# A change to a kernel

A Trainium2 kernel in raw Bass. Each change is traced through the code before it is run; then its result is given, and at the end why.

## The inputs

From the reference program:

~~~python
kernel_name = 'mk_gps_d1_gnn_r8_78e2d6'
~~~

The reference program's inputs, by name, type and shape:

~~~text
x: float32 [2500, 256]
src: int32 [42500]
dst: int32 [42500]
L0_gnn_W0: float32 [512, 256]
L0_gnn_b0: float32 [256]
L0_gnn_W1: float32 [512, 256]
L0_gnn_b1: float32 [256]
L0_gnn_W2: float32 [512, 256]
L0_gnn_b2: float32 [256]
L0_gnn_Wf: float32 [1024, 256]
L0_gnn_bf: float32 [256]
L0_mix_w_qkv: float32 [256, 768]
L0_mix_b_qkv: float32 [768]
L0_mix_kln_g: float32 [32]
L0_mix_kln_b: float32 [32]
L0_mix_vln_g: float32 [32]
L0_mix_vln_b: float32 [32]
L0_mix_w1: float32 [256, 256]
L0_mix_b1: float32 [256]
L0_mix_w2: float32 [256, 256]
L0_mix_b2: float32 [256]
L0_ffn_Wr: float32 [256, 8]
L0_ffn_br: float32 [8]
L0_ffn_ln_g: float32 [8, 256]
L0_ffn_ln_b: float32 [8, 256]
L0_ffn_W1: float32 [8, 256, 1024]
L0_ffn_b1: float32 [8, 1024]
L0_ffn_W2: float32 [8, 1024, 256]
L0_ffn_b2: float32 [8, 256]
~~~

## The kernel

This version passes the check below. Parts that the changes do not touch are left out, as marked.

~~~python
import contextlib
import numpy as np
import concourse.bass as bass
from concourse import mybir
ALU = mybir.AluOpType
ACT = mybir.ActivationFunctionType
AX_X = mybir.AxisListType.X
F32, F16 = mybir.dt.float32, mybir.dt.float16
I32, U32 = mybir.dt.int32, mybir.dt.uint32
P = 128
N = 2500
D = 256
KD = D // P
NT = (N + P - 1) // P
NP = NT * P
LAST = N - (NT - 1) * P
NC = NP // 512
# ... lines 18 to 35 stand in the diff
H = 1024
KH = H // P
TOPK = 2
# ... lines 39 to 43 left out
AT_B = NT * NP * 2
HALF = KD * NP * 2
def split_memory(mem):
    def view(off, dims, dt):
        size = 4 if dt in (F32, I32, U32) else 2
        n = int(np.prod(dims))
        v = mem[:, off // 2:(off + n * size) // 2]
        if dt != F16:
            v = v.bitcast(dt)
        if len(dims) == 2:
            v = v.rearrange("p (a b) -> p a b", b=dims[1])
        elif len(dims) == 3:
            v = v.rearrange("p (a b c) -> p a b c", b=dims[1], c=dims[2])
        elif len(dims) == 4:
            v = v.rearrange("p (a b c d) -> p a b c d", b=dims[1], c=dims[2], d=dims[3])
        return v
    return view
def build(nc, I, out):
    ctx = contextlib.ExitStack()
    with ctx:
# ... lines 64 to 66 left out
        view = split_memory(mem)
        ps = ctx.enter_context(nc.psum_tensor("ps", [P, 8, 512], F32))
        names = {}
        def S(name):
            if name not in names:
                names[name] = ctx.enter_context(nc.semaphore(name))
            return names[name]
# ... lines 74 to 76 left out
        at = view(0, [NC * NT, 512], F16)
# ... lines 78 to 91 left out
        wf3_hi = view(WR_B + 18432, [KD, D], F16)
        wf3_lo = view(WR_B + 19456, [KD, D], F16)
        w2_hi = view(WR_B + 20480, [KD, D], F16)
        w2_lo = view(WR_B + 21504, [KD, D], F16)
        m1_hi = view(WR_B + 22528, [KD, D], F16)
        m1_lo = view(WR_B + 23552, [KD, D], F16)
# ... lines 98 to 113 stand in the diff
        below = view(C_B + 1024, [P], F32)
        cols = view(C_B + 1536, [P], F32)
# ... lines 116 to 135 stand in the diff
        retb = view(C_B + 2544, [KD], F32)
        nmr = view(C_B + 2560, [NT], F32)
        std = view(C_B + 2640, [NT], F32)
        R_B = C_B + 2720 + 768
# ... lines 140 to 142 left out
        def temp(dims, dt):
            v = view(spot[0], dims, dt)
            spot[0] += -(-int(np.prod(dims)) * (2 if dt == F16 else 4) // 32) * 32
            assert spot[0] <= end[0]
            return v
# ... lines 148 to 153 left out
        wkvc = temp([KD, 512], F32)
        wq = temp([KD, D], F32)
        bkv = temp([512], F32)
        bout = temp([2, D], F32)
        msum = temp([KD, 16], F32)
        bsum = temp([16], F32)
# ... lines 160 to 171 stand in the diff
        wkv_hi = temp([KD, 512], F16)
        spot[0], end[0] = 4 * CHUNK, 5 * CHUNK
        kv_sq = temp([4, 512], F32)
# ... lines 175 to 178 left out
        w1 = temp([KD, D], F32)
        wqT = temp([KD, D + 1], F32)
        bias_kv = temp([512], F32)
        gbkv = temp([4, HC], F32)
        kvm = temp([KD, P], F32)
# ... lines 184 to 191 stand in the diff
                view(EW * e + 8192, [KH, D], F16), view(EW * e + 12288, [KH, D], F16)] for e in range(NE)]
        W1_HI, W1_LO, W2_HI, W2_LO = (i * 2048 for i in range(4))
        EWN = EW // 2
# ... lines 195 to 218 left out
        nblk, cum, cum2, base = small([NE]), small([NE]), small([NE]), small([NE])
# ... lines 220 to 251 left out
        G_BATCH, G_FOLD, G_H1, G_OUT = (8, 4, 4), (8, 4, 4), 4, 4
        OUT_BANK = (2, 3, 5)
        FOLD0 = sum(G_BATCH) * (NT // 4)
# ... lines 255 to 261 stand in the diff
            e.drain().then_inc(S("phase"), 1)
            e.wait_ge(S("phase"), 5 * NBAR_i[e])
        NBAR_i = {}
        def unsorted(e):
            return e.value_load(bad[0:1, 0:1], min_val=0, max_val=1 << 20)
# ... lines 267 to 269 left out
        HALF_LIST = [(wd_hi[:, l], wd_lo[:, l], stg[:, l, 0:2]) for l in range(3)]
# ... lines 271 to 273 left out
        def heads(v, first, n=8):
# ... lines 275 to 278 left out
        def _(sp):
            x = I["x"]
            sp.dma_start(samp_i, I["dsamp"]).then_inc(S("samp_in"), 16)
            sp.dma_start(pair, I["dpair"]).then_inc(S("pair_in"), 16)
            for q, (t0, t1) in enumerate(X_PARTS):
                sp.dma_start(acc[:, t0:t1, :], x[t0 * P:t1 * P, :].rearrange("(t p) d -> p t d", p=P)).then_inc(S(f"x_in{q}"), 16)
            sp.wait_ge(S("pad0"), 1)
            sp.dma_start(acc[0:LAST, NT - 1, :], x[(NT - 1) * P:N, :]).then_inc(S(f"x_in{len(X_PARTS) - 1}"), 16)
            sp.dma_start(wqkv, I["L0_mix_w_qkv"].rearrange("(r p) d -> p r d", p=P)).then_inc(S("wqkv_in"), 16)
            sp.dma_start(w1, I["L0_mix_w1"].rearrange("(r p) d -> p r d", p=P)).then_inc(S("w1_in"), 16)
            for l in range(3):
                sp.dma_start(stg[:, l, 0:4, :], I[f"L0_gnn_W{l}"].rearrange("(r p) d -> p r d", p=P)).then_inc(S("w_in"), 16)
                sp.dma_start(stg[:, l, 4:6, :], I["L0_gnn_Wf"][l * D:(l + 1) * D, :].rearrange("(r p) d -> p r d", p=P)).then_inc(S("w_in"), 16)
            sp.dma_start(stg3, I["L0_gnn_Wf"][3 * D:4 * D, :].rearrange("(r p) d -> p r d", p=P)).then_inc(S("w_in"), 16)
# ... lines 293 to 302 stand in the diff
            sp.dma_start(br, I["L0_ffn_br"].partition_broadcast(P)).then_inc(S("wr_in"), 16)
            for i in range(2 * NE):
                e, w = divmod(i, 2)
                if i < RAW_IN_AT:
                    sp.wait_ge(S("agg"), 2 * NC + -(-(8192 * i + 12288 + 8192) // (AT_B // NC)))
                if i == RAW_IN_AT:
                    sp.wait_ge(S("f3"), NT)
                src = (I["L0_ffn_W1"], I["L0_ffn_W2"])[w][e].rearrange("(k p) n -> p k n", p=P)
                sp.dma_start(ew_raw[i].rearrange("p (k n) -> p k n", k=(KD, KH)[w]), src).then_inc(S(f"ew_in{e}"), 16)
            barrier(sp)
            for q in range(NC):
                sp.wait_ge(S("xn2"), 4 * (q + 1))
                sp.dma_start(xrows[q * 512:(q + 1) * 512, :].rearrange("(t p) d -> p t d", p=P), xn2[:, 4 * q:4 * q + 4, :]).then_inc(S("xrows"), 16)
            sp.wait_ge(S("ew_lo"), 2 * NE)
            sp.dma_start(b2_all, I["L0_ffn_b2"].rearrange("e d -> (e d)").partition_broadcast(P)).then_inc(S("b2_in"), 16)
            barrier(sp)
            barrier(sp)
            for c in range(NC):
                for q, y_ in enumerate((y1, y2)):
                    rows = min(512, N - c * 512)
                    full = rows // P
                    r0 = q * NP + c * 512
                    sp.dma_start(y_[:, 4 * c:4 * c + full, :], yrows[r0:r0 + full * P, :].rearrange("(t p) d -> p t d", p=P)).then_inc(S(f"y_in{c}"), 16)
                    if rows % P:
                        sp.dma_start(y_[0:LAST, NT - 1, :], yrows[r0 + full * P:r0 + rows, :]).then_inc(S(f"y_in{c}"), 16)
            for c in range(NC):
                sp.wait_ge(S("final"), 4 * (c + 1))
                if c < NC - 1:
                    sp.dma_start(out[c * 512:(c + 1) * 512, :].rearrange("(t p) d -> p t d", p=P), acc[:, 4 * c:4 * c + 4, :]).then_inc(S("out"), 16)
            sp.dma_start(out[4 * (NC - 1) * P:(NT - 1) * P, :].rearrange("(t p) d -> p t d", p=P), acc[:, 4 * (NC - 1):NT - 1, :]).then_inc(S("out"), 16)
            sp.dma_start(out[(NT - 1) * P:N, :], acc[0:LAST, NT - 1, :]).then_inc(S("out"), 16)
            sp.wait_ge(S("out"), 16 * (NC + 1))
        @block.gpsimd
        def _(pool):
            pool.memset(ident, 0.0)
            pool.memset(below, 1.0)
            pool.memset(ones, 1.0)
            pool.memset(ones16, 1.0)
            pool.memset(onesq, 1.0)
            pool.memset(kv_n[:, :, D + P:D + P + 1], 1.0)
            pool.memset(kv_n[:, :, D + 2 * P + 1:D + 2 * P + 2], 1.0)
# ... lines 344 to 354 stand in the diff
            bd = blockdiag.rearrange("p (a c) -> p a c", c=HC)
            pool.affine_select(out=bd, in_=bd, compare_op=ALU.is_ge, fill=0.0, base=0,
                               pattern=[[-HC, 4], [0, HC]], channel_multiplier=1).then_inc(S("fill"), 1)
            pool.wait_ge(S("fill"), 2)
            pool.affine_select(out=bd, in_=bd, compare_op=ALU.is_ge, fill=0.0, base=HC - 1,
                               pattern=[[HC, 4], [0, HC]], channel_multiplier=-1)
# ... lines 361 to 370 stand in the diff
            pool.wait_ge(S("xn"), 1)
            pool.tensor_tensor(acc, acc, xn, ALU.add).then_inc(S("acc"), 1)
            pool.wait_ge(S("bias_in"), 16 * BIAS_DMAS)
            pool.tensor_tensor(bout[:, 0], bout[:, 0], bout[:, 1], ALU.add).then_inc(S("acc"), 1)
            pool.wait_ge(S("acc"), 2)
            pool.tensor_tensor(acc, acc, bout[:, 0:1, :].to_broadcast([P, NT, D]), ALU.add).then_inc(S("acc"), 1)
            for b in range(NT // 4):
                pool.wait_ge(S("kn"), b + 1)
                for t in range(4):
                    k3 = kv_n[:, t, 0:256].rearrange("p (h c) -> p h c", c=HC)
                    ins = pool.tensor_tensor(k3, k3, gbkv[:, 0:1, :].to_broadcast([P, HEADS, HC]), ALU.mult)
                ins.then_inc(S("kg"), 1)
                pool.wait_ge(S("kg"), b + 1)
                for t in range(4):
                    k3 = kv_n[:, t, 0:256].rearrange("p (h c) -> p h c", c=HC)
# ... lines 386 to 391 stand in the diff
                    for f in range(2):
                        n = 512 if c < NC - 1 else LASTC
                        pool.wait_ge(S("own"), 2 * NC * l + 2 * c + f + 1)
                        pool.tensor_tensor(tmp_p[:, f, 0:n], tmp_p[:, f, 0:n], has[:, c * 512:c * 512 + n], ALU.mult).then_inc(S("own_has"), 1)
            barrier(pool)
# ... lines 397 to 401 left out
            pool.iota(valid, [[0, 1]], base=0, channel_multiplier=1, allow_small_or_imprecise_dtypes=True).then_inc(S("blk"), 1)
            def gather(b):
                pool.wait_ge(S("e_turned"), b + 1)
                pool.indirect_dma_start(out=x_in[:, b % 2], out_offset=None, in_=xrows,
                                        in_offset=bass.IndirectOffsetOnAxis(ap=x_row[:, b:b + 1], axis=0)).then_inc(S(f"e_x{b % 2}"), 16)
            def scatter(b):
                pool.wait_ge(S("e_out"), b + 3)
                pool.indirect_dma_start(out=yrows, out_offset=bass.IndirectOffsetOnAxis(ap=y_row[:, b:b + 1], axis=0),
                                        in_=y_out[:, b % 2], in_offset=None).then_inc(S(f"e_y{b % 2}"), 16)
# ... lines 411 to 415 left out
            barrier(pool)
# ... lines 417 to 431 left out
            barrier(pool)
        @block.vector
        def _(v):
            steps = [0]
            def step(ins):
                steps[0] += 1
                ins.then_inc(S("v_step"), 1)
# ... lines 439 to 458 stand in the diff
                last = q == len(X_PARTS) - 1
                v.wait_ge(S(f"x_in{q}"), 32 if last else 16)
                for t in range(t0, t1 + last):
# ... lines 462 to 471 left out
            for i, (hi, lo, raw) in enumerate(HALF_LIST[:-1]):
                v.wait_ge(S("w_hi"), i + 1)
                ins = v.scalar_tensor_tensor(lo, raw, WS, hi, ALU.mult, ALU.subtract)
            ins.then_inc(S("w_lo"), 1)
            for i in range(2 * NC):
                k, c = divmod(i, NC)
                v.wait_ge(S("xt_hi"), i + 1)
# ... lines 479 to 495 stand in the diff
                v.tensor_reduce(msum[:, k].rearrange("p (s h) -> p h s", s=2),
                                wqkv[:, k].rearrange("p (h s c) -> p h s c", s=3, c=HC)[:, :, 1:3, :], AX_X, ALU.add)
            step(v.tensor_reduce(bsum, bkv.rearrange("p (s c) -> p s c", c=HC), AX_X, ALU.add))
            v.tensor_scalar(msum, msum, 1.0 / HC, None, ALU.mult)
            step(v.tensor_scalar(bsum, bsum, 1.0 / HC, None, ALU.mult))
# ... lines 501 to 506 left out
            v.tensor_tensor(bias_kv.rearrange("p (s c) -> p s c", c=HC), bkv.rearrange("p (s c) -> p s c", c=HC),
                            bsum.rearrange("p (s o) -> p s o", o=1).to_broadcast([P, 16, HC]), ALU.subtract).then_inc(S("wkvc"), 1)
            hi, lo, raw = HALF_LIST[-1]
            v.wait_ge(S("w_hi"), NSPLIT)
            v.scalar_tensor_tensor(lo, raw, WS, hi, ALU.mult, ALU.subtract).then_inc(S("w_lo"), 1)
            v.wait_ge(S("colsT"), 1)
            step(v.tensor_copy(cols, ps[:, 0, 0:P]))
            v.wait_ge(S("wqT"), 1)
            for G in range(KD):
                v.tensor_copy(wqT[:, G, 0:D], ps[:, 1, G * D:(G + 1) * D])
# ... lines 517 to 539 stand in the diff
                if b:
                    v.wait_ge(S("kn"), b)
                for t in range(4):
                    ins = v.scalar_tensor_tensor(kv_z[:, t], ps[:, t, :], 1.0 / WS, bias_kv, ALU.mult, ALU.add)
# ... lines 544 to 546 left out
                v.tensor_reduce(kst, kv_sq.rearrange("p t (s c) -> p (t s) c", c=HC), AX_X, ALU.add).then_inc(S("kv_var"), 1)
# ... lines 548 to 568 left out
            v.tensor_tensor(kvm, kvt, blockdiag.rearrange("p (o c) -> p o c", o=1).to_broadcast([P, KD, P]), ALU.mult).then_inc(S("kvm"), 1)
# ... lines 570 to 581 left out
            v.tensor_tensor(b1p, ps[:, 1, 0:KD], cols[:, 102:104], ALU.add).then_inc(S("m1_lo"), 1)
            for i in range(2 * NC):
# ... lines 584 to 587 left out
                v.tensor_tensor(h1_lo[:, f, c * 512:(c + 1) * 512], h1f[:, f], h1_hi[:, f, c * 512:(c + 1) * 512], ALU.subtract).then_inc(S("h1_lo"), 1)
            v.wait_ge(S("acc"), 3)
            for t in range(NT):
                if t % 2 == 0:
# ... lines 592 to 631 stand in the diff
            v.sem_inc(S("h_lo"), 4)
            v.sem_inc(S("pre"), 2)
            barrier(v)
            def low_weights(i):
                e, w = divmod(i, 2)
# ... lines 637 to 639 left out
                v.scalar_tensor_tensor(w_e[e][2 * w + 1].rearrange("p k n -> p (k n)"), ew_raw[i], WS,
                                       w_e[e][2 * w].rearrange("p k n -> p (k n)"), ALU.mult, ALU.subtract).then_inc(S("ew_lo"), 1)
# ... lines 642 to 644 left out
            for l in range(3):
                with v.Fori(0, NC) as c:
                    for u in range(4):
# ... lines 648 to 650 left out
                        v.scalar_tensor_tensor(acc[:, bass.ds(t, 1), :], ps[:, BANK[u]:BANK[u] + 1, D:2 * D], 1.0 / WS, acc[:, bass.ds(t, 1), :], ALU.mult, ALU.add).then_inc(S("g_lo"), 1)
# ... lines 652 to 655 left out
                def new_h(c, n):
                    v.wait_ge(S("agg"), NC * l + c + 1)
                    for f in range(2):
                        i = 2 * NC * l + 2 * c + f
                        v.wait_ge(S("h_lo"), i + 3)
                        v.tensor_tensor(tmp_t[:, f:f + 1, 0:n], ps[:, bass.ds(2 * (c % 2) + f, 1), 0:n],
                                        rcnt.rearrange("p (o n) -> p o n", o=1)[:, :, bass.ds(c * 512, n)], ALU.mult).then_inc(S("mean"), 1)
# ... lines 663 to 667 left out
                    for f in range(2):
                        i = 2 * NC * l + 2 * c + f
                        v.wait_ge(S("h_hi"), i + 1)
                        v.scalar_tensor_tensor(ht_lo[:, f, bass.ds(c * 512, n)], tmp_t[:, f, 0:n], 0.0,
                                               ht_hi[:, f, bass.ds(c * 512, n)], ALU.max, ALU.subtract).then_inc(S("h_lo"), 1)
# ... lines 673 to 681 left out
            for t in range(NT + 2):
                if t < NT:
                    v.wait_ge(S("f3"), t + 1)
                    v.scalar_tensor_tensor(acc[:, t], ps[:, BANK[t % 4], 0:D], 1.0 / WS, acc[:, t], ALU.mult, ALU.add).then_inc(S("f3_acc"), 1)
# ... lines 686 to 692 left out
            barrier(v)
            v.wait_ge(S("std"), 2)
            step(v.reciprocal(rstd, std))
            v.scalar_tensor_tensor(nmr, mv[:, :, 0], -1.0, rstd, ALU.mult, ALU.mult).then_inc(S("nmr"), 1)
# ... lines 697 to 737 left out
            src, dst = tot_a, tot_b
            s_ = 1
            while s_ < NT:
                v.tensor_tensor(dst[:, s_:NT], src[:, s_:NT], src[:, 0:NT - s_], ALU.add)
                step(v.tensor_copy(dst[:, 0:s_], src[:, 0:s_]))
                src, dst = dst, src
# ... lines 744 to 859 left out
            barrier(v)
            for t in range(NT):
# ... lines 862 to 865 left out
                v.scalar_tensor_tensor(acc[0:n, t], y2[0:n, t], wgt[0:n, 1, t:t + 1], acc[0:n, t], ALU.mult, ALU.add).then_inc(S("final"), 1)
        @block.scalar
        def _(a):
            a.wait_ge(S("consts"), 1)
            rows = [(I["L0_ffn_b1"].rearrange("e (j p) -> (e j) p", p=P), 0, NE * KH),
# ... lines 871 to 879 left out
            for s_ in range(2):
                a.dma_start(bkv[:, s_ * 256:(s_ + 1) * 256].rearrange("p (h c) -> p h c", c=HC), bq[1 + s_:2 + s_, :, :].to_broadcast([P, HEADS, HC])).then_inc(S("bias_in"), 16)
            for i, n in enumerate(("kln_g", "kln_b", "vln_g", "vln_b")):
                a.dma_start(gbkv[:, i], I[f"L0_mix_{n}"].partition_broadcast(P)).then_inc(S("bias_in"), 16)
            a.dma_start(bout[:, 0], I["L0_gnn_bf"].partition_broadcast(P)).then_inc(S("bias_in"), 16)
            a.dma_start(bout[:, 1], I["L0_mix_b2"].partition_broadcast(P)).then_inc(S("bias_in"), 16)
# ... lines 886 to 888 left out
            for i, (hi, lo, raw) in enumerate(HALF_LIST[:-1]):
                if i < 3:
                    a.wait_ge(S("wd"), i + 1)
                a.activation(hi, raw, ACT.Copy, scale=WS).then_inc(S("w_hi"), 1)
            for i in range(2 * NC):
                k, c = divmod(i, NC)
                a.wait_ge(S("xt"), i + 1)
# ... lines 896 to 908 stand in the diff
                if b:
                    a.wait_ge(S("kv_var"), b)
                a.activation(kv_sq, kv_z, ACT.Square).then_inc(S("kv_sq"), 1)
                if b == 0:
                    a.wait_ge(S("keycols"), 1)
# ... lines 914 to 924 left out
            a.activation(m1_hi, ps[:, 0, :].rearrange("p (k d) -> p k d", k=KD), ACT.Copy, scale=WS).then_inc(S("m1_hi"), 1)
# ... lines 926 to 928 left out
            for i in range(2 * NC):
# ... lines 930 to 935 left out
                a.activation(h1_hi[:, f, c * 512:(c + 1) * 512], h1f[:, f], ACT.Copy).then_inc(S("h1_hi"), 1)
                if f == 1:
                    counts(H10 + G_H1 * c, G_H1)
# ... lines 939 to 954 stand in the diff
                a.wait_ge(S(f"ew_in{e}"), 32)
                if i >= 2:
                    a.wait_ge(S("ew_lo"), i - 1)
                a.activation(w_e[e][2 * w].rearrange("p k n -> p (k n)"), ew_raw[i], ACT.Copy, scale=WS).then_inc(S("ew_hi"), 1)
            for l in range(3):
                with a.Fori(0, NC) as c:
                    for u in range(4):
                        t = 4 * c + u
                        a.wait_ge(S("g"), NT * l + t + 1)
                        a.activation(g_hi[:, bass.ds(t, 1), :], ps[:, BANK[u]:BANK[u] + 1, 0:D], ACT.Copy, scale=1.0 / WS).then_inc(S("g_hi"), 1)
                def new_h(c, n):
                    for f in range(2):
# ... lines 967 to 969 left out
                        a.activation(tmp_p[:, f:f + 1, 0:n], ps[:, bass.ds(4 + 2 * (c % 2) + f, 1), 0:n], ACT.Identity,
                                     bias=cols[:, 96 + 2 * l + f:97 + 2 * l + f], scale=1.0 / WS).then_inc(S("own"), 1)
                    for f in range(2):
                        i = 2 * NC * l + 2 * c + f
                        a.wait_ge(S("pre"), i + 3)
                        a.activation(ht_hi[:, f, bass.ds(c * 512, n)], tmp_t[:, f, 0:n], ACT.Relu).then_inc(S("h_hi"), 1)
# ... lines 976 to 984 left out
            barrier(a)
# ... lines 986 to 990 left out
            for h in range(NT // 2):
# ... lines 992 to 999 left out
                a.activation(yT[:, h % 2], ps[:, h % 2, :].rearrange("p (k n) -> p k n", n=P), ACT.Copy).then_inc(S("yT_in"), 1)
# ... lines 1001 to 1007 left out
            a.sem_inc(S("e_gelu"), 2)
            barrier(a)
            a.preload_act_table(ACT.Gelu)
            def gelu(b, u):
# ... lines 1012 to 1020 left out
                a.activation(h_hi[:, u], hf[:, u], ACT.Copy).then_inc(S("e_hi"), 1)
# ... lines 1022 to 1027 left out
            a.nop()
            barrier(a)
        @block.tensor
        def _(pe):
            def three(out_, w_hi, w_lo, x_hi, x_lo, first, last):
# ... lines 1033 to 1051 stand in the diff
                if i >= 4:
                    pe.wait_ge(S("xt_lo"), i - 3)
                for q in range(4):
                    ins = pe.transpose(ps[:, X_BANK[i % 4], q * P:(q + 1) * P], xn[:, 4 * c + q, k * P:(k + 1) * P], ident)
# ... lines 1056 to 1058 left out
            pe.wait_ge(S("widx"), 1)
            pe.transpose(ps[:, 0, 0:P], stack, ident).then_inc(S("colsT"), 1)
            pe.wait_ge(S("wkvc"), 1)
            pe.wait_ge(S("bad"), 1)
            for G in range(KD):
                for k in range(KD):
# ... lines 1065 to 1086 stand in the diff
            pe.wait_ge(S("xt_lo"), 2 * NC)
            pe.wait_ge(S("w_lo"), 2)
            def keys_values(b):
# ... lines 1090 to 1097 left out
            for b in range(NT // 4 + 1):
                if b < NT // 4:
                    g0 = sum(G_BATCH) * b
# ... lines 1101 to 1103 left out
                if b:
                    pe.wait_ge(S("k_ready"), b)
                    pe.wait_ge(S("keycols"), 1)
                    for t in range(4):
                        n = P if 4 * (b - 1) + t < NT - 1 else LAST
                        first, last = b == 1 and t == 0, b == NT // 4 and t == 3
# ... lines 1110 to 1144 left out
            for t in range(NT):
                if t >= 3:
                    pe.wait_ge(S("mix_acc"), t - 2)
                for k in range(KD):
                    n = slice(t * P, (t + 1) * P)
                    ins = three(ps[:, OUT_BANK[t % 3], 0:D], h1_hi[:, k, n], h1_lo[:, k, n], w2_hi[:, k], w2_lo[:, k], k == 0, k == KD - 1)
                ins.then_inc(S("mix_out"), 1)
                if t % 2:
                    sums(OUT0 + G_OUT * (t // 2), G_OUT)
# ... lines 1154 to 1181 stand in the diff
            barrier(pe)
            for l in range(3):
                with pe.Fori(0, NC) as c:
# ... lines 1185 to 1229 left out
            barrier(pe)
# ... lines 1231 to 1309 left out
def lay_out(inputs):
    arrays = {k: np.ascontiguousarray(v) for k, v in inputs.items() if k not in ("src", "dst")}
    src, dst = np.asarray(inputs["src"]), np.asarray(inputs["dst"])
# ... lines 1313 to 1330 left out
~~~

## The check

Each version is built for the chip and then run in the instruction-level simulator with its race detector on. The run must end, and the outputs must be finite and agree with the reference within bounds. A version can fail by a data race, a semaphore race, a deadlock, NaN or inf, wrong values, a read of memory that it has not written, or a refusal by the build. The simulator fills memory that was never written with NaN and refuses most reads of bytes that still belong to an earlier tile.

## Change 1, to the kernel above

~~~diff
--- before.py
+++ after.py
@@ -18,18 +18,21 @@
 LASTC = N - (NC - 1) * 512
 E_ALL = 42500
 NOWHERE = 4095
-GW = 16
+GW = 4
 NG = NP // GW
-GB = NG // 2
 STEP = 16
-WIN = 3 * P
+WIN = P
 NWIN = 2688
 NS = NWIN // P
 EC = (E_ALL + P - 1) // P
 KEYS = NT * GW
-PASSES = (E_ALL + WIN - 1) // WIN
-GC = 512 // GW
+UNIT = 4
+NU = NG // UNIT
+UC = 512 // (UNIT * GW)
 SETS = 4
+BG = SETS * UNIT
+EA = STEP * NWIN // P
+EA_ROWS = EA // STEP
 HEADS = 8
 HC = D // HEADS
 NE = 8
@@ -98,16 +101,12 @@
         RC_B = WR_B + 24576
         rcnt = view(RC_B, [NP], F32)
         has = view(RC_B + 10240, [NP], F16)
-        src_hot = view(RC_B, [SETS // 2, P, 6], F16)
-        key_hot = view(RC_B + SETS * 768, [SETS, 3, KEYS], F16)
-        iota_key = view(RC_B + SETS * 2688, [KEYS], F16)
-        iota_p = view(RC_B + SETS * 2688 + 640, [P, 6], F16)
-        key_now = view(RC_B + SETS * 2688 + 640 + 1536, [3, SETS], F32)
-        lo_now = view(RC_B + SETS * 2688 + 640 + 1536 + SETS * 12, [SETS // 2, 6], F16)
-        assert SETS * 2688 + 640 + 1536 + SETS * 18 <= 15360
+        src_hot = [view(RC_B + 4096 * i, [BG // 2, P, 2], F16) for i in range(2)]
+        key_hot = [view(RC_B + 8192 + 2560 * i, [BG // 2, KEYS, 2], F16) for i in range(2)]
+        iota_p = view(RC_B + 13312, [P, 2], F16)
+        iota_key = view(RC_B + 13824, [KEYS, 2], F16)
         C_B = RC_B + 15360
-        cols_t = view(C_B + 2720 + 768, [6, NG], F32)
-        key_t, lo_t = cols_t[:, 0:3], cols_t[:, 3:6]
+        key_t, lo_t = (view(C_B + 2720 + 768 + 2 * NG * i, [NG], F16) for i in range(2))
         R_B0 = C_B + 2720
         ident = view(C_B, [P], F32)
         ones = view(C_B + 512, [P], F32)
@@ -116,20 +115,15 @@
         ones16 = view(C_B + 2048, [2], F16)
         mv = view(C_B + 2112, [NT, 2], F32)
         rstd = view(C_B + 2304, [NT], F32)
-        grp = view(C_B + 2400, [2], F32)
-        cnts = view(C_B + 2416, [4], F32)
-        excess = view(C_B + 2432, [2], F32)
         viol = view(C_B + 2440, [1], F32)
-        widx = view(C_B + 2448, [2], U32)
         bad = view(C_B + 2456, [1], I32)
         eps = view(C_B + 2464, [1], F32)
         iota8 = view(C_B + 2496, [NE], F32)
         onesq = view(R_B0, [P], F16)
-        any_s, any_d = view(AT_B + 2 * HALF, [WIN], I32), view(AT_B + 2 * HALF + 1536, [WIN], I32)
-        any_k, any_lo = view(AT_B + 2 * HALF + 3072, [WIN], F32), view(AT_B + 2 * HALF + 4608, [WIN], F32)
-        any_a, any_b, any_c = (view(AT_B + 2 * HALF + 6144 + 3072 * i, [2, WIN], F32) for i in range(3))
-        any_i = view(AT_B + 2 * HALF + 15360, [WIN], I32)
-        ident16 = view(AT_B + 2 * HALF + 17408, [P], F16)
+        ANY_B = AT_B + 2 * HALF
+        any_s, any_d = view(ANY_B, [EA], I32), view(ANY_B + 1344, [EA], I32)
+        any_sf, any_df, any_now = (view(ANY_B + 2688 + 1344 * i, [EA], F32) for i in range(3))
+        iota_any, any_src, any_dst = (view(ANY_B + 6720 + 1024 * i, [512], F16) for i in range(3))
         blockdiag = view(R_B0 + 256, [P], F32)
         onecol = view(C_B + 2528, [1], F32)
         b1p = view(C_B + 2536, [KD], F32)
@@ -160,12 +154,19 @@
         stack = temp([P], F32)
         samp_i = temp([NS], I32)
         samp = temp([NS], F32)
-        lt = temp([NS, NG + 2], F16)
-        bounds = temp([NG + 2], F16)
+        samp_p, samp_c = temp([NS], I32), temp([NS], I32)
+        part, chunk = temp([NS], F32), temp([NS], F32)
+        lt = temp([NS, P + 2], F16)
+        bounds = temp([P + 2], F16)
+        chunk_is, chunk_lt = temp([NS, NC], F16), temp([NS, NC], F32)
+        iota_c, before, before16 = temp([NC], F32), temp([NC], F32), temp([NC], F16)
+        gbase = temp([NC], F32)
+        cnts, excess, over = temp([2, NC], F32), temp([NC], F32), temp([1], F32)
+        widx = temp([NC], U32)
         pair = temp([EC + 1], I32)
         cmp = temp([EC], F32)
-        win_s = temp([2, WIN], I32)
-        win_d = temp([2, WIN], I32)
+        win_s = temp([NC, WIN], I32)
+        win_d = temp([NC, WIN], I32)
         spot[0], end[0] = 3 * CHUNK, 4 * CHUNK
         kv_z = temp([4, 512], F32)
         kv_n = temp([4, 514], F32)
@@ -184,8 +185,8 @@
         sk = temp([KD], F32)
         kst = temp([4, 16], F32)
         kst2 = temp([4, 16], F32)
-        ka, kb, kc, klo = (view(i * 3072, [2, WIN], F32) for i in range(4))
-        ki = view(4 * 3072, [2, WIN], I32)
+        ki = view(0, [NC, WIN], I32)
+        ka, kc, klo = (view(2560 * (i + 1), [NC, WIN], F32) for i in range(3))
         st6 = view(R_B, [NT, 6], F32)
         EW = 16384
         w_e = [[view(EW * e, [KD, H], F16), view(EW * e + 4096, [KD, H], F16),
@@ -255,7 +256,7 @@
         H10 = FOLD0 + sum(G_FOLD)
         OUT0 = H10 + G_H1 * NC
         LAST0 = OUT0 + G_OUT * (NT // 2)
-        assert H10 == 3 * GC and OUT0 % SETS == 0 and LAST0 < NG
+        assert H10 == 3 * UC and OUT0 % SETS == 0 and LAST0 < NU
         BANK = (2, 3, 0, 1)
         def barrier(e):
             NBAR_i[e] = NBAR_i.get(e, 0) + 1
@@ -293,10 +294,11 @@
             sp.dma_start(stgw2, I["L0_mix_w2"].rearrange("(r p) d -> p r d", p=P)).then_inc(S("w_in"), 16)
             barrier(sp)
             with sp.If(unsorted(sp) > 0):
-                with sp.Fori(0, PASSES) as q:
-                    sp.wait_ge(S("any_read"), q + 1)
-                    for tab, dst in ((I["srcw"], any_s), (I["dstw"], any_d)):
-                        sp.dma_start(dst[0:GB], tab[bass.ds(q * (WIN // STEP), 1), :].to_broadcast([GB, WIN])).then_inc(S("any_in"), 16)
+                for tab, dst in ((I["srcw"], any_s), (I["dstw"], any_d)):
+                    rows = tab.rearrange("(p r) w -> p r w", r=EA_ROWS)
+                    for o in range(0, EA, WIN):
+                        n = min(WIN, EA - o)
+                        sp.dma_start(dst[:, o:o + n], rows[:, o // STEP, 0:n]).then_inc(S("any_in"), 16)
             sp.nop()
             barrier(sp)
             sp.dma_start(wr, I["L0_ffn_Wr"].rearrange("(k p) e -> p k e", p=P)).then_inc(S("wr_in"), 16)
@@ -344,11 +346,12 @@
             pool.memset(blockdiag, 1.0 / N)
             pool.memset(stack, 0.0)
             pool.memset(eps, EPS).then_inc(S("fill"), 1)
-            pool.iota(bounds, [[GW, NG + 2]], base=0, channel_multiplier=0, allow_small_or_imprecise_dtypes=True)
-            pool.iota(iota_key, [[1, KEYS]], base=1, channel_multiplier=0, allow_small_or_imprecise_dtypes=True)
-            pool.iota(iota_p, [[1, P], [0, 6]], base=0, channel_multiplier=0, allow_small_or_imprecise_dtypes=True)
+            pool.iota(bounds, [[1, P + 2]], base=0, channel_multiplier=0, allow_small_or_imprecise_dtypes=True)
+            pool.iota(iota_c, [[1, NC]], base=0, channel_multiplier=0, allow_small_or_imprecise_dtypes=True)
+            pool.iota(gbase, [[512, NC]], base=0, channel_multiplier=GW, allow_small_or_imprecise_dtypes=True)
+            pool.iota(iota_key, [[1, NT], [32, GW], [0, 2]], base=0, channel_multiplier=0, allow_small_or_imprecise_dtypes=True)
+            pool.iota(iota_p, [[1, P], [0, 2]], base=0, channel_multiplier=0, allow_small_or_imprecise_dtypes=True)
             pool.iota(iota8, [[1, NE]], base=0, channel_multiplier=0, allow_small_or_imprecise_dtypes=True)
-            pool.iota(grp, [[-GW * GB, 2]], base=0, channel_multiplier=-GW, allow_small_or_imprecise_dtypes=True)
             pool.wait_ge(S("fill"), 1)
             pool.affine_select(out=ident, in_=ident, compare_op=ALU.not_equal, fill=1.0, base=0,
                                pattern=[[-1, P]], channel_multiplier=1)
@@ -361,10 +364,10 @@
             pool.affine_select(out=below, in_=below, compare_op=ALU.is_gt, fill=0.0, base=0,
                                pattern=[[1, P]], channel_multiplier=-1).then_inc(S("consts"), 1)
             pool.wait_ge(S("widx"), 1)
-            for b in range(2):
+            for b in range(NC):
                 for tab, dst in ((I["srcw"], win_s), (I["dstw"], win_d)):
-                    pool.indirect_dma_start(out=dst[0:GB, b, :], out_offset=None, in_=tab,
-                                            in_offset=bass.IndirectOffsetOnAxis(ap=widx[0:GB, b:b + 1], axis=0)).then_inc(S("win_in"), 16)
+                    pool.indirect_dma_start(out=dst[:, b, :], out_offset=None, in_=tab,
+                                            in_offset=bass.IndirectOffsetOnAxis(ap=widx[:, b:b + 1], axis=0)).then_inc(S("win_in"), 16)
             pool.wait_ge(S("w_in"), 128)
             for l in range(3):
                 pool.tensor_tensor(stg[:, l, 0:2], stg[:, l, 0:2], stg[:, l, 2:4], ALU.subtract).then_inc(S("wd"), 1)
@@ -386,6 +389,7 @@
                     ins = pool.tensor_tensor(k3, k3, gbkv[:, 1:2, :].to_broadcast([P, HEADS, HC]), ALU.add)
                 ins.then_inc(S("k_ready"), 1)
             barrier(pool)
+            pool.iota(iota_any, [[1, 512]], base=0, channel_multiplier=0, allow_small_or_imprecise_dtypes=True).then_inc(S("any_iota"), 1)
             barrier(pool)
             with pool.Fori(0, 3) as l:
                 for c in range(NC):
@@ -439,20 +443,32 @@
                 v.wait_ge(S("v_step"), steps[0])
             v.memset(acc[:, NT - 1, :], 0.0).then_inc(S("pad0"), 1)
             v.wait_ge(S("samp_in"), 16)
-            step(v.tensor_copy(samp, samp_i))
+            v.tensor_scalar(samp_p, samp_i, 2, P - 1, ALU.logical_shift_right, ALU.bitwise_and)
+            step(v.tensor_scalar(samp_c, samp_i, 9, None, ALU.logical_shift_right))
+            v.tensor_copy(part, samp_p)
+            step(v.tensor_copy(chunk, samp_c))
             v.wait_ge(S("consts"), 1)
-            for c in range(NS):
-                ins = v.tensor_scalar(lt[:, c, :], bounds, samp[:, c:c + 1], None, ALU.is_gt)
-            ins.then_inc(S("lt"), 1)
+            def across(row, n):
+                return row.rearrange("p (o n) -> p o n", o=1).to_broadcast([P, NS, n])
+            def each(col, n):
+                return col.rearrange("p (s o) -> p s o", o=1).to_broadcast([P, NS, n])
+            step(v.tensor_tensor(chunk_lt, across(iota_c, NC), each(chunk, NC), ALU.is_gt))
+            v.tensor_tensor(chunk_is, across(iota_c, NC), each(chunk, NC), ALU.is_equal)
+            step(v.tensor_reduce(before, chunk_lt.rearrange("p s c -> p c s"), AX_X, ALU.add))
+            v.tensor_copy(before16, before)
+            v.tensor_tensor(lt, across(bounds, P + 2), each(part, P + 2), ALU.is_gt).then_inc(S("lt"), 1)
+            v.tensor_scalar(iota_key, iota_key, 1.0 / 32, None, ALU.mult)
             v.wait_ge(S("pair_in"), 16)
             step(v.tensor_tensor(cmp, pair[:, 0:EC], pair[:, 1:EC + 1], ALU.is_gt))
             step(v.tensor_reduce(viol, cmp, AX_X, ALU.add))
             v.wait_ge(S("counted"), 1)
-            step(v.tensor_copy(cnts[0:GB, :], ps[0:GB, 0, 0:4]))
-            step(v.tensor_scalar(cnts[0:GB, 0:2], cnts[0:GB, 0:2], -1.0, 0.0, ALU.add, ALU.max))
-            v.tensor_copy(widx[0:GB, :], cnts[0:GB, 0:2]).then_inc(S("widx"), 1)
-            step(v.tensor_tensor(excess[0:GB, :], cnts[0:GB, 2:4], cnts[0:GB, 0:2], ALU.subtract))
-            v.tensor_scalar(excess[0:GB, :], excess[0:GB, :], float(WIN // STEP), None, ALU.is_gt).then_inc(S("excess"), 1)
+            step(v.tensor_copy(cnts, ps[:, 0, 0:2 * NC].rearrange("p (q c) -> p q c", q=2)))
+            step(v.tensor_scalar(cnts[:, 0], cnts[:, 0], -1.0, 0.0, ALU.add, ALU.max))
+            v.tensor_copy(widx, cnts[:, 0]).then_inc(S("widx"), 1)
+            step(v.tensor_tensor(excess, cnts[:, 1], cnts[:, 0], ALU.subtract))
+            step(v.tensor_scalar(excess, excess, float(WIN // STEP), None, ALU.is_gt))
+            step(v.tensor_reduce(over, excess, AX_X, ALU.add))
+            v.tensor_tensor(viol, viol, over, ALU.add).then_inc(S("excess"), 1)
             v.wait_ge(S("badsum"), 1)
             v.tensor_copy(bad[0:1, :], ps[0:1, 1, 0:1]).then_inc(S("bad"), 1)
             for q, (t0, t1) in enumerate(X_PARTS):
@@ -479,17 +495,11 @@
                 v.tensor_tensor(ht_lo[:, k, c * 512:(c + 1) * 512], ps[:, X_BANK[i % 4], :],
                                 ht_hi[:, k, c * 512:(c + 1) * 512], ALU.subtract).then_inc(S("xt_lo"), 1)
             v.wait_ge(S("w_lo"), 1)
-            v.wait_ge(S("win_in"), 64)
-            g = slice(0, GB)
-            v.tensor_scalar(ki[g], win_s[g], 7, 4, ALU.logical_shift_right, ALU.logical_shift_left)
-            for b in range(2):
-                v.tensor_scalar(ka[g, b], win_d[g, b], grp[g, b:b + 1], None, ALU.add)
-            step(v.tensor_scalar(win_s[g], win_s[g], 127, None, ALU.bitwise_and))
-            v.tensor_scalar(kb[g], ka[g], 0.0, None, ALU.is_ge)
-            v.tensor_copy(klo[g], win_s[g])
-            step(v.tensor_tensor(kc[g], ki[g], ka[g], ALU.add))
-            step(v.scalar_tensor_tensor(ka[g], ka[g], float(GW), kb[g], ALU.is_lt, ALU.mult))
-            v.scalar_tensor_tensor(kc[g], kc[g], 1.0, ka[g], ALU.add, ALU.mult).then_inc(S("keys"), 1)
+            v.wait_ge(S("win_in"), 2 * 16 * NC)
+            v.tensor_scalar(ki, win_s, 31 * P, None, ALU.bitwise_and)
+            step(v.tensor_tensor(ka, win_d, gbase.rearrange("p (c o) -> p c o", o=1).to_broadcast([P, NC, WIN]), ALU.subtract))
+            v.scalar_tensor_tensor(kc, ka, 32.0 * P, ki, ALU.mult, ALU.add)
+            v.tensor_tensor(klo, win_s, ki, ALU.subtract).then_inc(S("keys"), 1)
             v.wait_ge(S("wqkv_in"), 16)
             v.wait_ge(S("bias_in"), 16 * BIAS_DMAS)
             for k in range(KD):
@@ -517,23 +527,20 @@
                 ins = v.tensor_copy(wqT[:, G, D:D + 1], cols[:, 104 + G:105 + G])
             ins.then_inc(S("wqT_in"), 1)
             v.wait_ge(S("keysT"), 1)
-            v.tensor_copy(key_t, ps[:, 4, 0:3 * NG].rearrange("p (j g) -> p j g", j=3))
-            v.tensor_copy(lo_t, ps[:, 5, 0:3 * NG].rearrange("p (j g) -> p j g", j=3)).then_inc(S("keycols"), 1)
+            v.tensor_scalar(key_t[:, 0:512], ps[:, 4, :], 1.0 / (32 * P), None, ALU.mult)
+            v.tensor_scalar(key_t[:, 512:NG], ps[:, 6, 0:P], 1.0 / (32 * P), None, ALU.mult)
+            v.tensor_copy(lo_t[:, 0:512], ps[:, 5, :])
+            v.tensor_copy(lo_t[:, 512:NG], ps[:, 6, P:2 * P]).then_inc(S("keycols"), 1)
             v.wait_ge(S("keycols"), 1)
-            def hots(g0, n):
-                with v.Fori(0, n // SETS) as k:
-                    v.wait_ge(S("hot"), SETS * k + g0 + 1)
-                    cols = bass.ds(SETS * k + g0, SETS)
-                    v.tensor_copy(key_now, key_t[:, :, cols])
-                    v.tensor_copy(lo_now.rearrange("p a (u j) -> p j (a u)", j=3), lo_t[:, :, cols]).then_inc(S("cols_now"), 1)
-                    v.wait_ge(S("cols_now"), k + (g0 // SETS + 1))
-                    for u in range(SETS):
-                        if u % 2 == 0:
-                            v.wait_ge(S("grp_sum"), SETS * k + (g0 + u + 2))
-                            v.tensor_tensor(src_hot[:, u // 2], iota_p, lo_now[:, u // 2:u // 2 + 1, :].to_broadcast([P, P, 6]), ALU.is_equal)
-                        for j in range(3):
-                            ins = v.tensor_scalar(key_hot[:, u, j, :], iota_key, key_now[:, j, u:u + 1], None, ALU.is_equal)
-                        ins.then_inc(S("hot"), 1)
+            def hots(u0, n):
+                for b in range(u0 // SETS, (u0 + n) // SETS):
+                    if b >= 2:
+                        v.wait_ge(S("grp_sum"), SETS * (b - 1))
+                    lo_b, key_b = (t[:, BG * b:BG * (b + 1)].rearrange("p (k o j) -> p k o j", o=1, j=2) for t in (lo_t, key_t))
+                    v.tensor_tensor(src_hot[b % 2], iota_p.rearrange("p (o n) j -> p o n j", o=1).to_broadcast([P, BG // 2, P, 2]),
+                                    lo_b.to_broadcast([P, BG // 2, P, 2]), ALU.is_equal)
+                    v.tensor_tensor(key_hot[b % 2], iota_key.rearrange("p (o n) j -> p o n j", o=1).to_broadcast([P, BG // 2, KEYS, 2]),
+                                    key_b.to_broadcast([P, BG // 2, KEYS, 2]), ALU.is_equal).then_inc(S("hot"), 1)
             for b in range(NT // 4):
                 g0 = sum(G_BATCH) * b
                 v.wait_ge(S("kv"), b + 1)
@@ -592,40 +599,28 @@
                     hots(OUT0 + G_OUT * (t // 2), G_OUT)
                 v.wait_ge(S("mix_out"), t + 1)
                 v.scalar_tensor_tensor(acc[:, t], ps[:, OUT_BANK[t % 3], 0:D], 1.0 / WS, acc[:, t], ALU.mult, ALU.add).then_inc(S("mix_acc"), 1)
-            hots(LAST0, NG - LAST0)
+            hots(LAST0, NU - LAST0)
             barrier(v)
             with v.If(unsorted(v) > 0):
-                v.memset(at, 0.0)
-                v.tensor_copy(ident16, ident).then_inc(S("any_zero"), 1)
-                v.sem_inc(S("any_read"), 1)
+                v.wait_ge(S("any_iota"), 1)
+                v.wait_ge(S("any_in"), 6 * 16)
+                v.tensor_copy(any_sf, any_s)
+                v.tensor_copy(any_df, any_d).then_inc(S("any_step"), 1)
+                v.sem_inc(S("any_sum"), 1)
                 v.sem_inc(S("any_out"), 1)
-                with v.Fori(0, PASSES) as q:
-                    v.wait_ge(S("any_in"), 32 * (q + 1))
-                    v.wait_ge(S("any_out"), NG * q + 1)
-                    v.tensor_scalar(any_i[g], any_s[g], 7, 4, ALU.logical_shift_right, ALU.logical_shift_left)
-                    for b in range(2):
-                        v.tensor_scalar(any_a[g, b], any_d[g], grp[g, b:b + 1], None, ALU.add)
-                    v.tensor_scalar(any_s[g], any_s[g], 127, None, ALU.bitwise_and).then_inc(S("any_step"), 1)
-                    v.wait_ge(S("any_step"), 4 * q + 1)
-                    v.tensor_copy(any_k[g], any_i[g])
-                    v.tensor_copy(any_lo[g], any_s[g]).then_inc(S("any_read"), 1)
-                    v.tensor_scalar(any_b[g], any_a[g], 0.0, None, ALU.is_ge).then_inc(S("any_step"), 1)
-                    v.wait_ge(S("any_step"), 4 * q + 2)
-                    v.tensor_tensor(any_c[g], any_a[g], any_k[g].rearrange("p (o w) -> p o w", o=1).to_broadcast([GB, 2, WIN]), ALU.add).then_inc(S("any_step"), 1)
-                    v.wait_ge(S("any_step"), 4 * q + 3)
-                    v.scalar_tensor_tensor(any_a[g], any_a[g], float(GW), any_b[g], ALU.is_lt, ALU.mult).then_inc(S("any_step"), 1)
-                    v.wait_ge(S("any_step"), 4 * q + 4)
-                    v.scalar_tensor_tensor(any_c[g], any_c[g], 1.0, any_a[g], ALU.add, ALU.mult).then_inc(S("any_keys"), 1)
-                    v.wait_ge(S("any_keysT"), q + 1)
-                    v.tensor_copy(key_t, ps[:, 4, 0:3 * NG].rearrange("p (j g) -> p j g", j=3))
-                    v.tensor_copy(lo_t, ps[:, 5, 0:3 * NG].rearrange("p (j g) -> p j g", j=3)).then_inc(S("any_cols"), 1)
-                    with v.Fori(0, NG) as gi:
-                        v.wait_ge(S("any_cols"), q + 1)
-                        v.wait_ge(S("any_out"), NG * q + gi + 1)
-                        for j in range(3):
-                            v.tensor_scalar(src_hot[:, 0, :, j], iota_p[:, :, 0], lo_t[:, j, bass.ds(gi, 1)], None, ALU.is_equal)
-                            ins = v.tensor_scalar(key_hot[:, 0, j, :], iota_key, key_t[:, j, bass.ds(gi, 1)], None, ALU.is_equal)
-                        ins.then_inc(S("any_hot"), 1)
+                v.wait_ge(S("any_step"), 1)
+                with v.Fori(0, NC) as c:
+                    v.tensor_copy(any_now, any_sf).then_inc(S("any_step"), 1)
+                    with v.Fori(0, NC) as k:
+                        with v.Fori(0, EA) as e:
+                            v.wait_ge(S("any_step"), (NC + 1) * c + k + 2)
+                            v.wait_ge(S("any_sum"), (NC * EA) * c + EA * k + e + 1)
+                            v.tensor_scalar(any_src, iota_any, any_now[:, bass.ds(e, 1)], None, ALU.is_equal)
+                            v.tensor_scalar(any_dst, iota_any, any_df[:, bass.ds(e, 1)], None, ALU.is_equal).then_inc(S("any_hot"), 1)
+                        v.wait_ge(S("any_sum"), (NC * EA) * c + EA * k + EA + 1)
+                        v.tensor_copy(at[:, bass.ds(NT * c + 4 * k, 4), :], ps[:, 0:4, :]).then_inc(S("any_out"), 1)
+                        v.tensor_scalar(any_now, any_now, -512.0, None, ALU.add).then_inc(S("any_step"), 1)
+                    v.tensor_scalar(any_df, any_df, -512.0, None, ALU.add)
             v.nop()
             v.sem_inc(S("g_lo"), 4)
             v.sem_inc(S("f3_acc"), 4)
@@ -896,13 +891,12 @@
                 a.activation(ht_hi[:, k, c * 512:(c + 1) * 512], ps[:, X_BANK[i % 4], :], ACT.Copy).then_inc(S("xt_hi"), 1)
             a.wait_ge(S("wkvc"), 1)
             a.activation(HALF_LIST[-1][0], HALF_LIST[-1][2], ACT.Copy, scale=WS).then_inc(S("w_hi"), 1)
-            def counts(g0, n):
-                c = g0 // GC
-                with a.Fori(0, n // SETS) as k:
-                    for u in range(SETS):
-                        a.wait_ge(S("grp_sum"), SETS * k + (g0 + u + 1 + SETS))
-                        a.activation(at[:, c * NT:(c + 1) * NT, bass.ds(GW * SETS * k + GW * (g0 + u - c * GC), GW)],
-                                     ps[:, 6 + u % 2, 0:KEYS].rearrange("p (s d) -> p s d", d=GW), ACT.Copy).then_inc(S("grp_free"), 1)
+            def counts(u0, n):
+                for u in range(u0, u0 + n):
+                    c, o = u // UC, UNIT * GW * (u % UC)
+                    a.wait_ge(S("grp_sum"), u + 1)
+                    a.activation(at[:, c * NT:(c + 1) * NT, o:o + UNIT * GW].rearrange("p s (g d) -> p s g d", d=GW),
+                                 ps[:, 6 + u % 2, 0:UNIT * KEYS].rearrange("p (g s d) -> p s g d", g=UNIT, d=GW), ACT.Copy).then_inc(S("grp_free"), 1)
             for b in range(NT // 4):
                 g0 = sum(G_BATCH) * b
                 a.wait_ge(S("kv_z"), b + 1)
@@ -939,16 +933,8 @@
             a.wait_ge(S("h1_lo"), 2 * NC)
             for i in range(NT // 2):
                 counts(OUT0 + G_OUT * i, G_OUT)
-            counts(LAST0, NG - LAST0)
+            counts(LAST0, NU - LAST0)
             barrier(a)
-            with a.If(unsorted(a) > 0):
-                with a.Fori(0, PASSES) as q:
-                    for c in range(NC):
-                        with a.Fori(0, GC) as gi:
-                            a.wait_ge(S("any_sum"), NG * q + GC * c + gi + 1)
-                            a.activation(at[:, c * NT:(c + 1) * NT, bass.ds(GW * gi, GW)], ps[:, 0, 0:KEYS].rearrange("p (s d) -> p s d", d=GW),
-                                         ACT.Copy).then_inc(S("any_out"), 1)
-            a.nop()
             barrier(a)
             def high_weights(i):
                 e, w = divmod(i, 2)
@@ -1033,19 +1019,15 @@
                 pe.matmul(out_, w_hi, x_hi, start=first, stop=False)
                 pe.matmul(out_, w_hi, x_lo, start=False, stop=False)
                 return pe.matmul(out_, w_lo, x_hi, start=False, stop=last)
-            pe.sem_inc(S("grp_sum"), SETS)
-            pe.sem_inc(S("grp_free"), 2)
-            pe.sem_inc(S("hot"), 1)
             pe.wait_ge(S("consts"), 1)
             pe.wait_ge(S("lt"), 1)
-            for q, lo in enumerate((0, GB, 1, GB + 1)):
+            for q in range(2):
                 for c in range(NS):
-                    ins = pe.matmul(ps[0:GB, 0, q:q + 1], lt[:, c, lo:lo + GB], ones16[:, 0:1], start=c == 0, stop=c == NS - 1)
+                    pe.matmul(ps[:, 0, NC * q:NC * (q + 1)], lt[:, c, q:q + P], chunk_is[:, c, :], start=c == 0, stop=False)
+                ins = pe.matmul(ps[:, 0, NC * q:NC * (q + 1)], onesq, before16, start=False, stop=True)
             ins.then_inc(S("counted"), 1)
             pe.wait_ge(S("excess"), 1)
-            pe.matmul(ps[0:1, 1, 0:1], ones[0:GB, 0:1], excess[0:GB, 0:1], start=True, stop=False)
-            pe.matmul(ps[0:1, 1, 0:1], ones[0:GB, 0:1], excess[0:GB, 1:2], start=False, stop=False)
-            pe.matmul(ps[0:1, 1, 0:1], ones[:, 0:1], viol, start=False, stop=True).then_inc(S("badsum"), 1)
+            pe.matmul(ps[0:1, 1, 0:1], ones[:, 0:1], viol, start=True, stop=True).then_inc(S("badsum"), 1)
             pe.wait_ge(S("xn"), 1)
             for i in range(2 * NC):
                 k, c = divmod(i, NC)
@@ -1065,22 +1047,25 @@
                     ins = pe.transpose(ps[:, 1, G * D + k * P:G * D + (k + 1) * P], wq[:, k, G * P:(G + 1) * P], ident)
             ins.then_inc(S("wqT"), 1)
             pe.wait_ge(S("keys"), 1)
-            for b in range(2):
-                for j in range(3):
-                    o = j * NG + b * GB
-                    pe.transpose(ps[:, 4, o:o + GB], kc[0:GB, b, j * P:(j + 1) * P], ident[0:GB, 0:GB])
-                    ins = pe.transpose(ps[:, 5, o:o + GB], klo[0:GB, b, j * P:(j + 1) * P], ident[0:GB, 0:GB])
+            pe.wait_ge(S("xt_lo"), 2 * NC)
+            for c in range(NC):
+                key_o, lo_o = ((4, c * P), (5, c * P)) if c < 4 else ((6, 0), (6, P))
+                pe.transpose(ps[:, key_o[0], key_o[1]:key_o[1] + P], kc[:, c], ident)
+                ins = pe.transpose(ps[:, lo_o[0], lo_o[1]:lo_o[1] + P], klo[:, c], ident)
             ins.then_inc(S("keysT"), 1)
-            def sums(g0, n):
-                with pe.Fori(0, n // SETS) as k:
-                    for u in range(SETS):
-                        pe.wait_ge(S("hot"), SETS * k + (g0 + u + 2))
-                        pe.wait_ge(S("grp_free"), SETS * k + (g0 + u + 1))
-                        for j in range(3):
-                            ins = pe.matmul(ps[:, 6 + u % 2, 0:KEYS], src_hot[:, u // 2, :, 3 * (u % 2) + j], key_hot[:, u, j, :], start=j == 0, stop=j == 2)
-                        ins.then_inc(S("grp_sum"), 1)
+            def sums(u0, n):
+                for u in range(u0, u0 + n):
+                    b, q = divmod(u, SETS)
+                    if q == 0:
+                        pe.wait_ge(S("hot"), b + 1)
+                    if u >= 2:
+                        pe.wait_ge(S("grp_free"), u - 1)
+                    for i in range(UNIT):
+                        k, j = divmod(UNIT * q + i, 2)
+                        ins = pe.matmul(ps[:, 6 + u % 2, i * KEYS:(i + 1) * KEYS], src_hot[b % 2][:, k, :, j], key_hot[b % 2][:, k, :, j], start=True, stop=True)
+                    ins.then_inc(S("grp_sum"), 1)
             def degrees(c):
-                pe.wait_ge(S("grp_free"), GC * (c + 1) + 2)
+                pe.wait_ge(S("grp_free"), UC * (c + 1))
                 for s_ in range(NT):
                     pe.matmul(ps[:, DEG_BANK[c], :], onesq, at[:, c * NT + s_, :], start=s_ == 0, stop=s_ == NT - 1)
             pe.wait_ge(S("wqT_in"), 1)
@@ -1154,28 +1139,23 @@
                 if t in (5, 9, 13):
                     degrees((t - 5) // 4)
             pe.wait_ge(S("mix_acc"), NT)
-            sums(LAST0, NG - LAST0)
+            sums(LAST0, NU - LAST0)
             degrees(3)
             degrees(4)
             barrier(pe)
             with pe.If(unsorted(pe) > 0):
-                pe.wait_ge(S("any_zero"), 1)
-                with pe.Fori(0, PASSES) as q:
-                    pe.wait_ge(S("any_keys"), q + 1)
-                    for b in range(2):
-                        for j in range(3):
-                            o = j * NG + b * GB
-                            pe.transpose(ps[:, 4, o:o + GB], any_c[0:GB, b, j * P:(j + 1) * P], ident[0:GB, 0:GB])
-                            ins = pe.transpose(ps[:, 5, o:o + GB], any_lo[0:GB, j * P:(j + 1) * P], ident[0:GB, 0:GB])
-                    ins.then_inc(S("any_keysT"), 1)
-                    for c in range(NC):
-                        with pe.Fori(0, GC) as gi:
-                            pe.wait_ge(S("any_hot"), NG * q + GC * c + gi + 1)
-                            pe.matmul(ps[:, 0, 0:KEYS].rearrange("p (s d) -> p s d", d=GW), ident16, at[:, c * NT:(c + 1) * NT, bass.ds(GW * gi, GW)], start=True, stop=False)
-                            for j in range(3):
-                                ins = pe.matmul(ps[:, 0, 0:KEYS], src_hot[:, 0, :, j], key_hot[:, 0, j, :], start=False, stop=j == 2)
+                with pe.Fori(0, NC) as c:
+                    with pe.Fori(0, NC) as k:
+                        def edges(e, first):
+                            pe.wait_ge(S("any_hot"), (NC * EA) * c + EA * k + e + 1)
+                            for i in range(4):
+                                ins = pe.matmul(ps[:, i, :], any_src[:, i * P:(i + 1) * P], any_dst, start=first, stop=False)
                             ins.then_inc(S("any_sum"), 1)
-                pe.wait_ge(S("any_out"), NG * PASSES + 1)
+                        pe.wait_ge(S("any_out"), NC * c + k + 1)
+                        edges(0, True)
+                        with pe.Fori(1, EA) as e:
+                            edges(e, False)
+                pe.wait_ge(S("any_out"), NC * NC + 1)
                 for c in range(NC):
                     degrees(c)
             pe.nop()
~~~

### Trace

1. Hunks in order.
- Constants: GW 4, NG 640, WIN 128, UNIT 4, NU 160, UC 32, BG 16, EA 336, EA_ROWS 21.
- Views: `src_hot`, `key_hot`, `iota_p`, `iota_key` at RC_B; `key_t`, `lo_t` become F16; `ANY_B` fallback views; `widx`, `cnts`, `excess` become temps; `ki, ka, kc, klo` at byte 0.
- Assert on UC and NU. SP fallback loads `any_s`, `any_d`.
- Pool: new iotas, ten window gathers, `iota_any` between two barriers.
- Vector: sample bounds in `lt`, `chunk_is`, `before16`; keys; `keycols`; `hots`; fallback.
- Scalar: `counts` unrolled, its fallback removed.
- Tensor: no initial `sem_inc`, bank 0 counting, key transposes in banks 4, 5, 6, `sums`, `degrees`, fallback.

2. Space. `src_hot` is 8·128·2·2 = 4096 B, twice. `key_hot` is 8·80·2·2 = 2560 B, twice, reaching 13312. `iota_p` takes 512, reaching 13824; `iota_key` takes 320, reaching 14144, under 15360. `key_t` and `lo_t` take 2560 B where 3840 stood. In the temps, `lt` with `bounds` and the windows fall from about 13.3 KB to 10.9 KB, and the new small ones add about 1.4 KB, so the chunk does not grow. The fallback ends at 6720 + 3072 = 9792, under the former 17664.

3. Unit numbering. Batches give 16·5 = 80, folds bring 96 = 3·32, OUT0 is 116, LAST0 is 156, and 4 units remain. The assert holds, and every call stays a multiple of SETS.

4. Are the sample counts right? `part = (d>>2)&127` and `chunk = d>>9`. `lt` column m is part < m, multiplied by `chunk_is`; `onesq` with `before16` adds samples of earlier chunks. `before` is at most 21, exact in F16. The second group starts in bank 0 at columns 5 to 9 and clears written bits of the whole bank, but the first group is already finished, and the Trainium skill's PSUM page says only bits are cleared, not data. The `step` after the reduce orders `before` ahead of its copy; `lt` increments after `chunk_is` and `before16` on the same FIFO engine.

5. Does a window of 128 cover a group? The start is 16·(n0−1) and the need is 16·n1, so the test `> 8` fires only with eight samples inside one group, at least 113 edges. The average is 42500/2500·4 = 68, so ordinary random degrees stay below. If it fires, the kernel takes the fallback. Padding destination 4095 has chunk 7 and adds to no column.

6. Ten gathers of 16 give 160, and the vector waits `2 * 16 * NC` = 160. `widx` is written before its increment, and the pool waits on it. The index reaches about 2656, within 2688 rows. How `lay_out` fills rows of the new WIN is left out.

7. Keys. `ki` = src & 3968, `ka` = dst − (512c+4p), `kc` = 4096·ka + ki, at most 2^24 in size, exact. Scaling gives ka + s/32. `iota_key` starts as s + 32d and is scaled to s/32 + d in the same s-outer, d-inner order. Could F16 rounding create a false match? For ka ≥ 4 the value stays at or above 4, for ka ≤ −1 it stays below zero, and values in 0 to 4 are multiples of 1/32, exact. Source 4095 gives s = 31, which no key has, and `klo` of at most 127. `ki` finishes before the `step` on `ka` passes.

8. `iota_key` takes the pattern `[[1, NT], [32, GW], [0, 2]]`, three dims, onto an 80×2 output. The element counts agree, 160. No printed line compares dim lists, so this stays a small build doubt.

9. Bank 6 for the fifth chunk: could it clash with transposed x? `pe.wait_ge(S("xt_lo"), 2 * NC)` puts all vector reads before it, and `xt_hi` precedes each `xt_lo`. Unit 0 later writes bank 6: PE needs `hot` ≥ 1, which the vector gives only after waiting on `keycols`, incremented by the last read of bank 6.

10. `hots`: set 0 and set 1 need no wait. Set 2 waits `grp_sum` 4, so set 0's four units have read buffer 0. Set 39 waits 152, meaning units 0 to 151, sets 0 to 37; right. PE at unit 0 waits `hot` 1, at unit 80 `hot` 21, at unit 156 `hot` 40; there are 40 increments. `grp_free` at unit 2 waits 1 and at unit 159 waits 158, so the bank of unit u−2 has been drained. Scalar waits `grp_sum` u+1. The removed pre-increments (4, 2, 1) are matched by constants dropped from every printed wait, `degrees` included: 32, 64, up to 160.

11. Deadlock in the interleaving? The earlier vector wait for the later half of a set needed 4b actual sums; now 4b−4 suffices. PE needs the whole set, but calls are set-aligned on both sides, and the PE-to-scalar distance of two banks is unchanged. No cycle appears. Calls inside omitted lines are not visible.

12. Operands. `lo_b` broadcast is [P,8,128,2], three free dims; `key_b` likewise. Group 2k+j of the set maps to `divmod(UNIT * q + i, 2)`. Four outputs fill 320 of 512 columns of one bank, each with `start=True, stop=True` on its own columns, so a cleared bit loses no sum. `counts` maps group i of unit u to columns 16(u%32)+4i+d, which equals 4·(group in chunk)+d. Its reads and writes have three free dims and come from PSUM on the scalar engine, which is legal.

13. Aliasing with `at`. `kc` and `klo` live at bytes 5120 to 10240 of chunk 0. The first `counts` writes there after `grp_sum` 1, which follows `hot`, `keycols` and `keysT`, so the transposes have read them.

14. `iota_any` is now written on every run, at ANY_B+6720. Who else touches these bytes? The write sits between `barrier(pool)` calls. Printed sorted-path work in that interval on the other engines is nops and semaphore increments, and the old fallback treated the same bytes as free there. The two barriers order it with both sides. Scalar now has two barriers in a row; each needs all five arrivals, counted cumulatively, so an early sixth cannot stand in for a missing arrival.

15. Fallback. DMAs: 3 pieces × 2 × 16 = 96, as waited. `any_step`: 2 before k=0, 3 before k=1, 7 after c=0, 8 at c=1, matching 6c+k+2. `any_sum` starts at 1 and PE adds one per edge column. `any_out` starts at 1 and ends at 26 = NC·NC+1. Sorted inputs skip it, unless the window test of step 5 fires. `stop=False` throughout leaves the read of an unclosed sum, which, by the Trainium skill's PSUM page, the hardware allows when synchronised.

16. Forecast. No printed line breaks. The riskiest new access is bank 6 holding keys before the first sums, closed by `v.wait_ge(S("keycols"), 1)` ahead of every `hot`. Remaining doubt lies in the iota's dim list and in omitted lines. The version should pass.

Verdict before the run: it passes the check (chance of passing: 82 in 100).

### Result

The version passed the check.

## Why change 1 passed

A near version failed with a semaphore race:

~~~text
SemaphoreRace: DVE (I-895) waits for semaphore $136 win_in >= 64, which can be met by Pool (I-194) (incremented it to 16), Pool (I-197) (incremented it to 32), Pool (I-200) (incremented it to 48), Pool (I-203) (incremented it to 64) and also by Pool (I-212) (incremented it to 112), Pool (I-215) (incremented it to 128), Pool (I-218) (incremented it to 144), Pool (I-221) (incremented it to 160): on hardware the wait may pass after either.
~~~

From that version to this one:

~~~diff
--- before.py
+++ after.py
@@ -496,5 +496,5 @@
                                 ht_hi[:, k, c * 512:(c + 1) * 512], ALU.subtract).then_inc(S("xt_lo"), 1)
             v.wait_ge(S("w_lo"), 1)
-            v.wait_ge(S("win_in"), 64)
+            v.wait_ge(S("win_in"), 2 * 16 * NC)
             v.tensor_scalar(ki, win_s, 31 * P, None, ALU.bitwise_and)
             step(v.tensor_tensor(ka, win_d, gbase.rearrange("p (c o) -> p c o", o=1).to_broadcast([P, NC, WIN]), ALU.subtract))
@@ -936,4 +936,5 @@
             counts(LAST0, NU - LAST0)
             barrier(a)
+            barrier(a)
             def high_weights(i):
                 e, w = divmod(i, 2)
~~~

The riskiest point is the gathers' count. The loop `for b in range(NC):` over two tables issues ten `indirect_dma_start` calls. Each adds 16 to `win_in`, so the full count is 160. The Vector engine reads all of `win_s` and `win_d` in single instructions after `v.wait_ge(S("win_in"), 2 * 16 * NC)`, which is 160. That equals everything ever added, so no subset of the gathers can meet it.

The near version kept `v.wait_ge(S("win_in"), 64)`, the count that fitted four gathers. Its message says 64 can be met by the increments of I-194, I-197, I-200 and I-203, and also by those of I-212, I-215, I-218 and I-221. Even in issue order, six gathers would be outstanding at 64, so `ki` and `ka` could read windows that have not landed.

The deciding rule comes from the message, and the Trainium skill's DMA page agrees: engines finish independently, and DMAs in flight on one semaphore can fill each other's count. Only the full sum shows that all data has landed.

For the step that follows, `gbase` and the keys stay exact: the largest `kc` is 4096·4095 + 3968 = 16777088, below 2^24.

On a chip. No chip run of this version is shown, and a pass in the simulator leaves that open.

The trace in hindsight. The forecast was right. Step 6 decided it: ten gathers of 16 give 160, equal to the wait. It checked the total but did not spell out that a smaller value would be ambiguous. Recounted and agreeing: 14144 B of views, units 80, 96, 116 and 156, the last set's wait of 152, 40 `hot` increments, 96 on `any_in`, and 26 on `any_out`. The pass settles the doubt of step 8 about the iota's dims for the build. Steps 6 and 11 rested partly on omitted lines (`lay_out`, interleaved calls). Step 5 guessed that random degrees stay below the threshold. No printed result shows whether the fallback of step 15 was run.

To carry over. When a change alters how many DMAs add to one shared semaphore, recount the wait that guards all their data: it must equal the sum of every increment that is ordered neither after the wait nor after theirs, since a smaller value leaves some of the data unguarded and, where the increments are not ordered among themselves, can be met by different subsets.
